# A change to a kernel

A Trainium2 kernel in Tile for eight cores. Each change is traced through the code before it is run; then its result is given, and at the end why.

## The inputs

From the reference program:

~~~python
kernel_name = 'mk_conv_preact_d2_conv_nhwc32_3b29c3'
_drawn_inputs = setup_float32
def setup_float32(seed: int = 0):
    np.random.seed(seed)
    _w = jnp.asarray
    def _rec_inputs():
        import jax
        import jax.numpy as jnp
        _gk = jax.random.key(0)
        x = -7.109e-05 + 0.9999 * jax.random.normal(jax.random.fold_in(_gk, 1), (8, 512, 512, 32), jnp.float32)
        return x
    x = _rec_inputs()
    def _L0_conv_setup():
        import jax, jax.numpy as jnp
        import numpy as np
        B, H, Wd, C = (8, 512, 512, 32)
        MODES = 32
        key = jax.random.key(0)
        k1, k2 = jax.random.split(key)
        x = jax.random.normal(k1, (B, H, Wd, C), dtype=jnp.float32)
        scale = (2.0 / (C + C)) ** 0.5
        W = jax.random.normal(k2, (MODES, MODES, C, C), dtype=jnp.float32) * scale
        return {'x': x, 'W': W}
    _L0_conv_all = _L0_conv_setup()
    _L0_conv_in = {k: v for k, v in _L0_conv_all.items() if k in ('W', )}
    del _L0_conv_all
    def _L1_conv_setup():
        import jax, jax.numpy as jnp
        import numpy as np
        from jax import lax
        K = 5
        PAD = K - 1
        PAD_L = PAD // 2
        PAD_R = PAD - PAD_L
        def _mvcnn_down(inputs, w, b):
            kernel = jnp.transpose(w[:, :, 0, :], (1, 0, 2))
            def conv_row(x):
                return lax.conv_general_dilated(x, kernel, window_strides=(1,), padding=[(PAD_L, PAD_R)], dimension_numbers=('NWC', 'WIO', 'NWC'))
            rows = jnp.transpose(inputs, (1, 0, 2, 3))
            def step(carry, row):
                x = row + carry
                r = jax.nn.relu(conv_row(x) + b)
                return (r, r)
            init = jnp.zeros_like(rows[0])
            _, out_rows = lax.scan(step, init, rows)
            return jnp.transpose(out_rows, (1, 0, 2, 3))
        key = jax.random.key(0)
        k1, k2 = jax.random.split(key)
        B, H, W, C = (16, 256, 256, 32)
        inputs = jax.random.normal(k1, (B, H, W, C), dtype=jnp.float32)
        w = jax.random.normal(k2, (C, K, 1, C), dtype=jnp.float32) * 0.05
        b = jnp.zeros((C,), dtype=jnp.float32)
        return {'inputs': inputs, 'w': w, 'b': b}
    _L1_conv_all = _L1_conv_setup()
    _L1_conv_in = {k: v for k, v in _L1_conv_all.items() if k in ('w', 'b', )}
    del _L1_conv_all
    return {
        "x": x,
        "L0_conv_W": _L0_conv_in["W"],
        "L1_conv_w": _L1_conv_in["w"],
        "L1_conv_b": _L1_conv_in["b"],
    }
def setup_float32(seed=0):
    import zlib
    import numpy as np
    out = dict(_drawn_inputs(seed))
    spreads = {'L1_conv_b': (0.0, 0.1)}
    factors = {}
    for name, (base, spread) in spreads.items():
        noise = np.random.default_rng([zlib.crc32(name.encode()), seed]).standard_normal(out[name].shape)
        drawn = base * np.exp(spread * noise) if base else spread * noise
        out[name] = jnp.asarray(drawn.astype(out[name].dtype))
    for name, factor in factors.items():
        out[name] = (out[name] * factor).astype(out[name].dtype)
    return out
def setup_inputs():
    return {k: jnp.asarray(v).astype(jnp.bfloat16) for k, v in setup_float32(0).items()}
~~~

## The kernel

This version passes the check below. Lines that stand in the diff are not repeated here, as marked.

~~~python
import numpy as np
import ml_dtypes
from concourse import mybir
import concourse.bass as bass
from concourse.libnrt import logical_to_physical_core_id, get_dma_mask_from_physical
BF = mybir.dt.bfloat16
FP = mybir.dt.float32
ALU = mybir.AluOpType
ACTF = mybir.ActivationFunctionType
# ... lines 10 to 20 stand in the diff
        "x": (("core_a", "core_b", "hbm"), None, None, None),
        "L0_conv_W": (("core_a", "core_b", "hbm"), None, None, None),
    }
def _consts():
    b16 = ml_dtypes.bfloat16
    k = np.arange(32)
    t = np.arange(512)
    ang = 2 * np.pi * ((t[:, None] * k[None, :]) % 512) / 512.0
    cos, sin = np.cos(ang), np.sin(ang)
    F = np.stack([cos, -sin], -1).reshape(4, 128, 64).transpose(1, 0, 2)
    Gre = np.stack([cos, -sin], -1)
    Gim = np.stack([sin, cos], -1)
    G = np.stack([Gre, Gim], 1).reshape(4, 128, 2, 64).transpose(1, 0, 2, 3)
    a = np.where(k == 0, 1.0, 2.0) / N
    Rt = np.concatenate([(cos * a).T, (sin * a).T], 0)
    Rt = Rt.reshape(64, 64, 2, 4).transpose(0, 2, 1, 3)
    E = np.stack([cos, -sin], -1).reshape(512, 64).T
    E2 = np.zeros((128, 2, 512))
    E2[:64, 0] = E
    E2[64:, 1] = E
    I = np.eye(128)
    c = np.arange(128) % 32
    D = (c[:, None] == c[None, :]).astype(float)
    A = (c[:, None] // 2 == c[None, :] // 2).astype(np.float32) / (2.0 * N)
    J = np.zeros((128, 64))
    J[2 * k + 1, 2 * k] = -1.0
# ... lines 47 to 60 stand in the diff
    credit = [nc.alloc_semaphore(f"credit{i}") for i in range(SLOTS)]
    csent = nc.alloc_semaphore("csent")
    stored = nc.alloc_semaphore("stored")
    dsem = tc.alloc_semaphore("dsem", fresh=True)
    keep_np, big_np, rt_np, f32_np = _consts()
    keep_d = nc.inline_tensor(keep_np, "ckeep")
    big_d = nc.inline_tensor(big_np, "cbig")
    rt_d = nc.inline_tensor(rt_np, "crt")
    f32_d = nc.inline_tensor(f32_np, "cf32")
    import contextlib
    with contextlib.ExitStack() as st:
        cpool = st.enter_context(tc.sbuf_pool(name="const", bufs=1))
        xpool = st.enter_context(tc.sbuf_pool(name="x", bufs=1))
        keep = cpool.tile([128, keep_np.shape[1]], BF, name="keep")
        E2 = keep[:, 0:1024].rearrange("p (a b) -> p a b", a=2)
# ... lines 76 to 87 stand in the diff
        for wc in range(4):
            for hc in range(4):
                xt[hc, wc] = xpool.tile([128, 4096], BF, name=f"x{hc}_{wc}")
# ... lines 91 to 130 stand in the diff
            m = get_dma_mask_from_physical(s, d)
            bits = [i for i in range(16) if m >> i & 1]
            k = (s * 4) % len(bits)
            return sum(1 << b for b in (bits + bits)[k:k + ND])
        with tc.tile_critical(name="comm", done={(dsem, 1): [ost[:], rcv[:]]}) as section:
            g.sem_inc(dsem, 1)
            for arm in g.switch_core_id(n=128):
                rank = arm.logical % 8
                chip0 = arm.logical - rank
                if rank == 0:
                    for k in range(NCH - SLOTS):
                        g.wait_ge(stored, k + 1)
                        for r in range(1, 8):
                            d = logical_to_physical_core_id(chip0 + r)
                            m = get_dma_mask_from_physical(arm.pa.phys, d)
                            g.remote_sem_update(remote_sem=credit[k % SLOTS], local_sem=csent, pid=d % 8, routing_id=arm.pa.rid, dma_engine_mask=m & -m)
                    g.wait_ge(csent, (NCH - SLOTS) * 7)
                else:
                    d = logical_to_physical_core_id(chip0)
                    m = mask_for(arm.pa.phys, d)
                    for k in range(NCH):
                        g.wait_ge(ready, k + 1)
                        if k >= SLOTS:
                            g.wait_ge(credit[k % SLOTS], k // SLOTS)
                        g.remote_dma(rcv[:, k % SLOTS, rank - 1, :], ost[:, k % RING, :], remote_sem=arrive[k % SLOTS], local_sem=sent[k % RING],
                                     pid=d % 8, routing_id=arm.pa.rid, dma_engine_mask=m)
                    for i in range(RING):
                        g.wait_ge(sent[i], ((NCH - 1 - i) // RING + 1) * ND)
        pman.__exit__(None, None, None)
        za = ACT.partition_id() >> 4
# ... lines 161 to 198 stand in the diff
                    PE.matmul(X[:, gg, :], lhsT=Z[:, ri, 4 * gg:4 * gg + 4, :].rearrange("p a b -> p (a b)"), rhs=G[:, wc, ri, :],
                              start=state["x"], stop=True, skip_group_check=True)
# ... lines 201 to 249 stand in the diff
        Yd = pdp.tile([128, 8, 32, 2], BF, name="Yd")
        Ysb = pdp.tile([64, 8, 128], BF, name="Ysb")
# ... lines 252 to 308 stand in the diff
        DVE.tensor_tensor(out=tb, in0=V[:, 4:5], in1=V[:, 5:6], op=ALU.add)
        DVE.tensor_tensor(out=vc, in0=ta, in1=tb, op=ALU.add)
# ... lines 311 to 442 stand in the diff
            if case == 0:
                with tc.manual_schedule(engines={ET.SP}):
                    dmas = {}
                    def fin(k):
                        n = SP.keepalive_nop([SP.lower_ap(rcv[:, k % SLOTS])])
                        for d in dmas[k]:
                            tc.add_manual_dep(n.ins, d.ins.name, mybir.DependencyInfo(mybir.DependencyClass.Sync, mybir.DependencyReason.DATA), reason="stored")
                        SP.sem_inc(stored, 1)
# ... lines 451 to 462 stand in the diff
~~~

## The check

Each version is built for the chip and then run in the instruction-level simulator with its race detector on. The run must end, and the outputs must be finite and agree with the reference within bounds. A version can fail by a data race, a semaphore race, a deadlock, NaN or inf, wrong values, a read of memory that it has not written, or a refusal by the build. The simulator fills memory that was never written with NaN and refuses most reads of bytes that still belong to an earlier tile. Tile gives a tile its slot at its first write; tiles of one tag take their slots in the order in which the code first writes them, while other ready work may be reordered; a deadlock over slots is found when the kernel is built.

## Change 1, to the kernel above

~~~diff
--- before.py
+++ after.py
@@ -10,11 +10,13 @@
 ET = mybir.EngineType
 H = 512
 N = 512 * 512
-NCH = 64
-RING = 3
-SLOTS = 2
+CR = 4
+NCH = H // CR
+RING = 4
+SLOTS = 5
 ND = 4
-BR = 32
+TB = 8
+DEPTH = 2
 EPS = 1e-5
 def input_shard_spec():
     return {
@@ -47,14 +49,14 @@
     J[2 * k, 2 * k + 1] = 1.0
     cb = lambda v: np.ascontiguousarray(v.reshape(v.shape[0], -1)).astype(b16)
     keep = np.concatenate([cb(E2), cb(I), np.ones((128, 128), b16)], 1)
-    return keep, np.concatenate([cb(F), cb(G), cb(D), cb(J)], 1), cb(Rt), np.concatenate([A, np.eye(128, dtype=np.float32), np.ones((128, 128), np.float32)], 1)
+    return keep, np.concatenate([cb(F), cb(G), cb(D), cb(J)], 1), cb(Rt), A
 def kernel(tc, ins, outs):
     nc = tc.nc
     x, W, cw, cbias = ins["x"], ins["L0_conv_W"], ins["L1_conv_w"], ins["L1_conv_b"]
     out = outs[0]
     PE, ACT, DVE, SP, g = nc.tensor, nc.scalar, nc.vector, nc.sync, nc.gpsimd
-    ost = nc.alloc_sbuf_tensor("ost", [128, RING, 1024], BF)
-    rcv = nc.alloc_sbuf_tensor("rcv", [128, SLOTS, 7, 1024], BF)
+    ost = nc.alloc_sbuf_tensor("ost", [128, RING, 512], BF)
+    rcv = nc.alloc_sbuf_tensor("rcv", [128, SLOTS, 7, 512], BF)
     ready = nc.alloc_semaphore("ready")
     sent = [nc.alloc_semaphore(f"sent{i}") for i in range(RING)]
     arrive = [nc.alloc_semaphore(f"arrive{i}") for i in range(SLOTS)]
@@ -76,12 +78,15 @@
         I = keep[:, 1024:1152]
         ones = keep[:, 1152:1280]
         W3 = cpool.tile([128, 3, 128], BF, name="W3")
-        kap4 = cpool.tile([128, 4, 128], BF, name="kap4")
+        kapD = cpool.tile([128, 128], BF, name="kapD")
         bb = cpool.tile([128, 1], BF, name="bb")
         bf = cpool.tile([128, 1], FP, name="bf")
         sm = [cpool.tile([128, 8], FP, name=f"sm{i}") for i in range(4)]
-        sc = [cpool.tile([128, 1], FP, name=f"sc{i}") for i in range(24)]
-        u = [cpool.tile([128, 130], BF, name=f"u{i}") for i in range(2)]
+        sct = cpool.tile([128, 24], FP, name="sct")
+        sc = [sct[:, i:i + 1] for i in range(24)]
+        hib = cpool.tile([128, 1], BF, name="hib")
+        uL = [cpool.tile([128, 76], BF, name=f"uL{i}") for i in range(2)]
+        uR = [cpool.tile([128, 76], BF, name=f"uR{i}") for i in range(2)]
         ptmp = tc.sbuf_pool(name="tmpc", bufs=1)
         xt = {}
         xv = x[0].rearrange("(hc h) w c -> hc h (w c)", h=128)
@@ -91,40 +96,45 @@
         tp_ = ptmp.__enter__()
         big = tp_.tile([128, big_np.shape[1]], BF, name="big")
         Rt = tp_.tile([64, 2, 64, 4], BF, name="Rt")
-        f32c = tp_.tile([128, 384], FP, name="f32c")
+        Agg = tp_.tile([128, 128], FP, name="Agg")
         F = big[:, 0:256].rearrange("p (a b) -> p a b", a=4)
         G = big[:, 256:768].rearrange("p (a r b) -> p a r b", a=4, r=2)
         D = big[:, 768:896]
         J = big[:, 896:960]
-        Agg, If, onesf = f32c[:, 0:128], f32c[:, 128:256], f32c[:, 256:384]
-        wq = tp_.tile([128, 160], BF, name="wq")
+        wq = W3[:].rearrange("p a b -> p (a b)")[:, 0:160]
         M3 = tp_.tile([128, 3, 128], BF, name="M3")
-        diag = tp_.tile([128, 128], FP, name="diag")
-        SP.dma_start(out=big[:], in_=big_d[:, :])
-        for wc in range(4):
-            for hc in range(4):
-                t = xt[hc, wc]
-                SP.dma_start(out=t[:], in_=xv[hc, :, wc * 4096:(wc + 1) * 4096])
+        def load(wc, hc):
+            SP.dma_start(out=xt[hc, wc][:], in_=xv[hc, :, wc * 4096:(wc + 1) * 4096])
+        pW = tc.sbuf_pool(name="pW", bufs=1, side="right")
+        Wsb = pW.__enter__().tile([128, 8, 1024], BF, name="Wsb")
         pb = tc.sbuf_pool(name="pb", bufs=1)
         pbp = pb.__enter__()
-        pW = tc.sbuf_pool(name="pW", bufs=1, side="right")
-        Wsb = pW.__enter__().tile([128, 8, 1024], BF, name="Wsb")
         XB = pbp.tile([128, 8, 32, 4, 2], BF, name="XB")
         pa = tc.sbuf_pool(name="pa", bufs=1)
         pap = pa.__enter__()
         wmine = pap.tile([128, 1024], BF, name="wmine")
+        SP.dma_start(out=big[:], in_=big_d[:, :])
+        for hc in range(4):
+            load(0, hc)
+        SP.dma_start(out=keep[:], in_=keep_d[:, :])
+        for hc in range(4):
+            load(1, hc)
         for k in range(4):
-            ACT.dma_start(out=wmine[32 * k:32 * k + 32, :].rearrange("c (x d) -> c x d", d=32), in_=W[k].rearrange("x c d -> c x d"))
-        ACT.dma_start(out=keep[:], in_=keep_d[:, :])
-        ACT.dma_start(out=f32c[:], in_=f32_d[:, :])
-        ACT.dma_start(out=Rt[:].rearrange("p a b c -> p (a b c)"), in_=rt_d[:, :])
+            SP.dma_start(out=wmine[32 * k:32 * k + 32, :].rearrange("c (x d) -> c x d", d=32), in_=W[k].rearrange("x c d -> c x d"))
         for k in range(4):
-            ACT.dma_start(out=wq[32 * k:32 * k + 32, :], in_=cw.rearrange("i k o c -> i (k o c)"))
-            ACT.dma_start(out=bb[32 * k:32 * k + 32, :], in_=cbias.rearrange("(c o) -> c o", o=1))
+            SP.dma_start(out=wq[32 * k:32 * k + 32, :], in_=cw.rearrange("i k o c -> i (k o c)"))
+            SP.dma_start(out=bb[32 * k:32 * k + 32, :], in_=cbias.rearrange("(c o) -> c o", o=1))
+        for hc in range(4):
+            load(2, hc)
+        SP.dma_start(out=Agg[:], in_=f32_d[:, :])
+        SP.dma_start(out=Rt[:].rearrange("p a b c -> p (a b c)"), in_=rt_d[:, :])
+        for hc in range(4):
+            load(3, hc)
         pman = tc.manual_schedule(engines={ET.Pool})
         pman.__enter__()
         with tc.collective(replica_groups=[list(range(8))], shared_outs=[Wsb[:]], sems=1) as cc:
             (recv,) = cc.sems
+            g.keepalive_nop([g.lower_ap(xt[3, 3][:])])
             cc.remote_dma_broadcast_einops(Wsb[:], wmine[:], remote_sem=recv, repeat="R p f -> S p R f")
             cc.wait_inc(recv, 16, acquire=[Wsb[:]])
         def mask_for(s, d):
@@ -161,38 +171,46 @@
         zs = SP.partition_id() >> 4
         pid = SP.partition_id()
         st.enter_context(tc.manual_schedule(engines={ET.PE, ET.Activation, ET.DVE}))
-        DVE.memset(XB[:].rearrange("p a b c d -> p (a b c d)"), 0.0)
         for i in range(4):
             DVE.memset(sm[i][:], 0.0)
-        for i in range(2):
-            DVE.memset(u[i][:], 0.0)
-        DVE.memset(M3[:].rearrange("p a b -> p (a b)"), 0.0)
-        DVE.tensor_copy(out=bf[:], in_=bb[:])
+        for t in uL + uR:
+            DVE.memset(t[:], 0.0)
         eps = sc[23]
-        DVE.memset(eps[:], EPS)
-        for s in (-1, 0, 1):
-            for ri in range(4):
-                for ro in range(4):
-                    k = 4 * s + ri - ro + 2
-                    if 0 <= k < 5:
-                        DVE.tensor_copy(out=M3[32 * ri:32 * ri + 32, s + 1, 32 * ro:32 * ro + 32], in_=wq[32 * ri:32 * ri + 32, 32 * k:32 * k + 32])
+        DVE.memset(eps, EPS)
+        DVE.memset(XB[:].rearrange("p a b c d -> p (a b c d)"), 0.0)
+        def build_m3():
+            DVE.memset(M3[:].rearrange("p a b -> p (a b)"), 0.0)
+            DVE.tensor_copy(out=bf[:], in_=bb[:])
+            for s in (-1, 0, 1):
+                for ri in range(4):
+                    for ro in range(4):
+                        k = 4 * s + ri - ro + 2
+                        if 0 <= k < 5:
+                            DVE.tensor_copy(out=M3[32 * ri:32 * ri + 32, s + 1, 32 * ro:32 * ro + 32], in_=wq[32 * ri:32 * ri + 32, 32 * k:32 * k + 32])
+        psX = tc.psum_pool(name="psX", bufs=1)
+        ppx = psX.__enter__()
+        X = ppx.tile([128, 8, 64], FP, name="X")
+        SS = ppx.tile([128, 1], FP, name="st")
         psA = tc.psum_pool(name="psA", bufs=1)
         pp = psA.__enter__()
-        X = pp.tile([128, 8, 64], FP, name="X")
-        SS = pp.tile([128, 1], FP, name="SS")
         state = {"ss": True, "x": True}
         def squares(wc, hc):
-            sqs = []
-            for hf in range(4):
+            res = []
+            for qt in range(4):
                 s = pap.tile([128, 1024], BF, name="sq", bufs=3)
-                src = xt[hc, wc][:, hf * 1024:(hf + 1) * 1024]
-                if (hc + hf) % 3 == 2:
+                src = xt[hc, wc][:, qt * 1024:(qt + 1) * 1024]
+                if qt == 1 or (qt == 3 and hc % 2):
                     ACT.activation(s[:], src, ACTF.Square)
                 else:
                     DVE.tensor_tensor(out=s[:], in0=src, in1=src, op=ALU.mult)
-                for j in range(8):
-                    PE.matmul(SS[:], lhsT=s[:, j * 128:(j + 1) * 128], rhs=ones[:, 0:1], start=state["ss"], stop=True, skip_group_check=True)
-                    state["ss"] = False
+                res.append(s)
+                if qt < 3:
+                    continue
+            return res
+        def ssmm(s):
+            for j in range(8):
+                PE.matmul(SS[:], lhsT=s[:, j * 128:(j + 1) * 128], rhs=ones[:, 0:1], start=state["ss"], stop=True, skip_group_check=True)
+                state["ss"] = False
         def stage2(wc, Z):
             for gg in range(8):
                 for ri in range(2):
@@ -201,49 +219,89 @@
                     state["x"] = False
         pendz = None
         for wc in range(4):
-            zt = [pp.tile([128, 8, 64], FP, name="z", bufs=5) for _ in range(4)]
+            zt = [pp.tile([128, 8, 64], FP, name="z", bufs=6) for _ in range(4)]
             for hc in range(4):
-                for c in range(32):
-                    PE.matmul(zt[c // 8][:, c % 8, :], lhsT=xt[hc, wc][:, c::32], rhs=F[:, hc, :], start=(hc == 0 and c % 8 == 0), stop=True, skip_group_check=True)
-                if pendz is not None and hc == 0:
-                    stage2(*pendz)
-                    pendz = None
-                squares(wc, hc)
-            Z = pap.tile([128, 2, 32, 32], BF, name="Zsb", bufs=1)
-            for b in range(4):
-                src = zt[b][:].rearrange("p c (k r) -> p r k c", r=2)
-                dst = Z[:, :, :, 8 * b:8 * b + 8]
-                if b % 2 == 0:
-                    ACT.copy(dst, src)
+                def zmm(c0):
+                    for c in range(c0, c0 + 8):
+                        PE.matmul(zt[c // 8][:, c % 8, :], lhsT=xt[hc, wc][:, c::32], rhs=F[:, hc, :], start=(hc == 0 and c % 8 == 0), stop=True, skip_group_check=True)
+                def sq(qt):
+                    s = pap.tile([128, 1024], BF, name="sq", bufs=3)
+                    src = xt[hc, wc][:, qt * 1024:(qt + 1) * 1024]
+                    if qt == 1 or (qt == 3 and hc % 2):
+                        ACT.activation(s[:], src, ACTF.Square)
+                    else:
+                        DVE.tensor_tensor(out=s[:], in0=src, in1=src, op=ALU.mult)
+                    return s
+                if wc == 2 and hc == 0:
+                    build_m3()
+                last = wc == 3 and hc == 3
+                sqs = [sq(0), sq(1), sq(2)]
+                zmm(0)
+                zmm(8)
+                if not last:
+                    ssmm(sqs[0])
+                    sqs.append(sq(3))
+                zmm(16)
+                if not last:
+                    ssmm(sqs[1])
+                zmm(24)
+                if last:
+                    Z = pap.tile([128, 2, 32, 32], BF, name="Zsb", bufs=1)
+                    def evac(b):
+                        src = zt[b][:].rearrange("p c (k r) -> p r k c", r=2)
+                        dst = Z[:, :, :, 8 * b:8 * b + 8]
+                        if b % 2 == 0:
+                            ACT.copy(dst, src)
+                        else:
+                            DVE.tensor_copy(out=dst, in_=src)
+                    for b in range(4):
+                        evac(b)
+                    ssmm(sqs[0])
+                    sqs.append(sq(3))
+                    ssmm(sqs[1])
+                    ssmm(sqs[2])
+                    stage2(wc, Z)
+                    ssmm(sqs[3])
                 else:
-                    DVE.tensor_copy(out=dst, in_=src)
-            pendz = (wc, Z)
-        stage2(*pendz)
+                    if pendz is not None and hc == 0:
+                        stage2(*pendz)
+                        pendz = None
+                    ssmm(sqs[2])
+                    ssmm(sqs[3])
+                    if hc == 3:
+                        Z = pap.tile([128, 2, 32, 32], BF, name="Zsb", bufs=1)
+                        for b in range(4):
+                            src = zt[b][:].rearrange("p c (k r) -> p r k c", r=2)
+                            dst = Z[:, :, :, 8 * b:8 * b + 8]
+                            if b % 2 == 0:
+                                ACT.copy(dst, src)
+                            else:
+                                DVE.tensor_copy(out=dst, in_=src)
+                        pendz = (wc, Z)
+        m1, nm1, var1, s1, is1, Nm = sc[0:6]
+        DVE.tensor_copy(out=sm[0][0:32, 1:2], in_=X[0:32, 0, 0:1])
         DVE.tensor_copy(out=sm[0][:, 0:1], in_=SS[:])
-        DVE.tensor_copy(out=sm[0][0:32, 1:2], in_=X[0:32, 0, 0:1])
-        Xs = pap.tile([128, 8, 64], FP, name="Xs")
-        ACT.copy(Xs[:], X[:])
         psA.__exit__(None, None, None)
         psB = tc.psum_pool(name="psB", bufs=1)
         pp = psB.__enter__()
-        st1 = pp.tile([128, 2], FP, name="st")
-        PE.matmul(st1[:], lhsT=Agg, rhs=sm[0][:, 0:2], start=True, stop=True)
-        m1, nm1, var1, s1, is1, Nm = [sc[i][:] for i in range(6)]
+        st1 = ppx.tile([128, 2], FP, name="st")
+        PE.matmul(st1[:], lhsT=Agg[:], rhs=sm[0][:, 0:2], start=True, stop=True)
         DVE.tensor_copy(out=m1, in_=st1[:, 1:2])
         DVE.tensor_scalar(out=nm1, in0=m1, scalar1=-1.0, scalar2=None, op0=ALU.mult)
+        DVE.scalar_tensor_tensor(out=var1, in0=m1, scalar=nm1, in1=st1[:, 0:1], op0=ALU.mult, op1=ALU.add)
+        ACT.activation(is1, var1, ACTF.Sqrt, bias=eps)
         DVE.tensor_scalar(out=Nm, in0=m1, scalar1=float(N), scalar2=None, op0=ALU.mult)
-        DVE.scalar_tensor_tensor(out=var1, in0=m1, scalar=nm1, in1=st1[:, 0:1], op0=ALU.mult, op1=ALU.add)
-        ACT.activation(is1, var1, ACTF.Sqrt, bias=eps[:])
         DVE.reciprocal(out=s1, in_=is1)
         for j in range(4):
             q = slice(32 * j, 32 * j + 32)
-            src = Xs[q].rearrange("p g (k r) -> p (g k) r", r=2)
+            src = X[q].rearrange("p g (k r) -> p (g k) r", r=2)
             dst = XB[q, :, :, j, :].rearrange("p g k r -> p (g k) r")
             if j % 2 == 0:
                 DVE.tensor_scalar(out=dst, in0=src, scalar1=s1[q], scalar2=None, op0=ALU.mult)
             else:
                 ACT.activation(dst, src, ACTF.Copy, scale=s1[q])
-        DVE.tensor_scalar(out=XB[0:32, 0, 0, 0, 0:1], in0=Xs[0:32, 0, 0:1], scalar1=Nm[0:32], scalar2=s1[0:32], op0=ALU.subtract, op1=ALU.mult)
+            if j == 0:
+                DVE.tensor_scalar(out=XB[0:32, 0, 0, 0, 0:1], in0=X[0:32, 0, 0:1], scalar1=Nm[0:32], scalar2=s1[0:32], op0=ALU.subtract, op1=ALU.mult)
         pa.__exit__(None, None, None)
         pd = tc.sbuf_pool(name="pd", bufs=1)
         pdp = pd.__enter__()
@@ -252,57 +310,86 @@
         XD = pdp.tile([128, 8, 64], BF, name="XD")
         P = pdp.tile([64, 32, 64], BF, name="P")
         junk = pdp.tile([128, 512], BF, name="junk")
-        def extract(src, dst, engs):
-            for j in range(4):
-                q = slice(32 * j, 32 * j + 32)
-                s = src[q, :, :, j, :]
-                d = dst[q].rearrange("p k (g e) -> p g k e", e=8)
-                if engs[j] == "A":
-                    ACT.copy(d, s)
-                else:
-                    DVE.tensor_copy(out=d, in_=s)
-        MX = pp.tile([128, 8, 8, 4, 8], FP, name="MX")
+        diag = pdp.tile([128, 128], FP, name="diag")
+        onesf = pdp.tile([128, 128], FP, name="onesf")
+        def extract(src, dst, g0, eng, j):
+            q = slice(32 * j, 32 * j + 32)
+            ng = src.shape[1]
+            s = src[q, :, :, j, :]
+            d = dst[q, :, 8 * g0:8 * (g0 + ng)].rearrange("p k (g e) -> p g k e", e=8)
+            if eng == "A":
+                ACT.copy(d, s)
+            else:
+                DVE.tensor_copy(out=d, in_=s)
+        def ident(hf):
+            XI = pp.tile([128, 4, 8, 4, 8], FP, name="A")
+            for gg in range(0, 4, 2):
+                PE.matmul(XI[:, gg:gg + 2].rearrange("p a b c d -> p (a b c d)"), lhsT=D,
+                          rhs=XB[:, 4 * hf + gg:4 * hf + gg + 2].rearrange("p a b c d -> p (a b c d)"), start=True, stop=True, skip_group_check=True)
+            return XI
+        Ydf = Yd[:].rearrange("p k y r -> p k (y r)")
+        XI0 = ident(0)
+        MX = pp.tile([128, 8, 8, 4, 8], FP, name="B")
         for gg in range(8):
             for kg in range(8):
                 PE.matmul(MX[:, gg, kg], lhsT=Wsb[:, gg, kg * 128:(kg + 1) * 128],
                           rhs=XB[:, gg, 4 * kg:4 * kg + 4].rearrange("p a b c -> p (a b c)"), start=True, stop=True, skip_group_check=True)
+            if gg == 3:
+                for j in range(4):
+                    extract(XI0, XD[:], 0, "A", j)
+                for j in range(4):
+                    extract(MX[:, 0:4], Ydf, 0, "DDDA"[j], j)
         pW.__exit__(None, None, None)
         pdT = tc.sbuf_pool(name="pT", bufs=1, side="right")
         T = pdT.__enter__().tile([128, 64, 128], BF, name="T")
-        extract(MX, Yd[:].rearrange("p k y r -> p k (y r)"), "ADAD")
-        Yp = pp.tile([64, 8, 128], FP, name="Yp")
+        for j in range(4):
+            extract(MX[:, 4:8], Ydf, 4, "DADA"[j], j)
+        XI1 = ident(1)
+        Yp = pp.tile([64, 8, 128], FP, name="B")
         for kg in range(8):
             PE.matmul(Yp[:, kg], lhsT=Yd[:, kg].rearrange("p y r -> p (y r)"), rhs=I, start=True, stop=True, skip_group_check=True)
-        XI = pp.tile([128, 8, 8, 4, 8], FP, name="MX")
-        for gg in range(0, 8, 2):
-            PE.matmul(XI[:, gg:gg + 2].rearrange("p a b c d -> p (a b c d)"), lhsT=D,
-                      rhs=XB[:, gg:gg + 2].rearrange("p a b c d -> p (a b c d)"), start=True, stop=True, skip_group_check=True)
         ACT.copy(Ysb[:, 0:4], Yp[:, 0:4])
         DVE.tensor_copy(out=Ysb[:, 4:8], in_=Yp[:, 4:8])
-        extract(XI, XD[:], "ADAD")
-        PP = pp.tile([64, 32, 64], FP, name="MX")
+        PP = pp.tile([64, 32, 64], FP, name="B")
         Yf = Ysb[:].rearrange("p k e -> p (k e)")
         for d in range(32):
             PE.matmul(PP[0:32, d], lhsT=Yf[:, d::32], rhs=I[0:64, 0:64], start=True, stop=True, skip_group_check=True)
             PE.matmul(PP[32:64, d], lhsT=Yf[:, d::32], rhs=J[0:64, :], start=True, stop=True, skip_group_check=True)
+        for j in range(4):
+            extract(XI1, XD[:], 4, "ADAD"[j], j)
         ACT.copy(P[:, 0:16], PP[:, 0:16])
         DVE.tensor_copy(out=P[:, 16:32], in_=PP[:, 16:32])
+        def tstage(d0, nd, tag):
+            tp = pp.tile([128, nd, 256], FP, name=tag)
+            for i in range(nd):
+                for par in range(2):
+                    PE.matmul(tp[64 * par:64 * par + 64, i], lhsT=P[:, d0 + i, :], rhs=Rt[:, par].rearrange("p a b -> p (a b)"), start=True, stop=True, skip_group_check=True)
+            for i in range(0, nd, 2):
+                dst = T[:].rearrange("p q (r d) -> p d (q r)", d=32)[:, d0 + i:d0 + i + 2]
+                if (d0 + i) % 8 == 6:
+                    DVE.tensor_copy(out=dst, in_=tp[:, i:i + 2])
+                else:
+                    ACT.copy(dst, tp[:, i:i + 2])
         y2 = Yd[:].rearrange("p k y r -> p (k y r)")
         xd2 = XD[:].rearrange("p k e -> p (k e)")
         S = sm[1]
-        DVE.scalar_tensor_tensor(out=junk[:], in0=xd2, scalar=4.0 / N, in1=y2, op0=ALU.mult, op1=ALU.mult, accum_out=S[:, 0:1])
-        DVE.scalar_tensor_tensor(out=junk[0:32, 0:64], in0=xd2[0:32, 0:64], scalar=-2.0 / N, in1=y2[0:32, 0:64], op0=ALU.mult, op1=ALU.mult, accum_out=S[0:32, 1:2])
-        DVE.scalar_tensor_tensor(out=junk[:], in0=y2, scalar=2.0 / N, in1=y2, op0=ALU.mult, op1=ALU.mult, accum_out=S[:, 2:3])
-        DVE.scalar_tensor_tensor(out=junk[0:32, 0:64], in0=y2[0:32, 0:64], scalar=-1.5 / N, in1=y2[0:32, 0:64], op0=ALU.mult, op1=ALU.mult, accum_out=S[0:32, 3:4])
+        DVE.memset(onesf[:], 1.0)
         DVE.scalar_tensor_tensor(out=S[0:32, 4:5], in0=y2[0:32, 0:1], scalar=0.5 / N, in1=y2[0:32, 0:1], op0=ALU.mult, op1=ALU.mult)
         DVE.scalar_tensor_tensor(out=S[0:32, 5:6], in0=y2[0:32, 1:2], scalar=-0.5 / N, in1=y2[0:32, 1:2], op0=ALU.mult, op1=ALU.mult)
         DVE.tensor_copy(out=S[0:32, 6:7], in_=y2[0:32, 0:1])
-        st2 = pp.tile([128, 8], FP, name="st")
-        PE.matmul(st2[:, 0:7], lhsT=Agg, rhs=S[:, 0:7], start=True, stop=True)
+        DVE.scalar_tensor_tensor(out=junk[:], in0=y2, scalar=2.0 / N, in1=y2, op0=ALU.mult, op1=ALU.mult, accum_out=S[:, 2:3])
+        DVE.scalar_tensor_tensor(out=junk[0:32, 0:64], in0=y2[0:32, 0:64], scalar=-1.5 / N, in1=y2[0:32, 0:64], op0=ALU.mult, op1=ALU.mult, accum_out=S[0:32, 3:4])
+        DVE.scalar_tensor_tensor(out=junk[:], in0=xd2, scalar=4.0 / N, in1=y2, op0=ALU.mult, op1=ALU.mult, accum_out=S[:, 0:1])
+        DVE.scalar_tensor_tensor(out=junk[0:32, 0:64], in0=xd2[0:32, 0:64], scalar=-2.0 / N, in1=y2[0:32, 0:64], op0=ALU.mult, op1=ALU.mult, accum_out=S[0:32, 1:2])
+        tstage(0, 4, "A")
+        tstage(4, 8, "B")
+        st2 = ppx.tile([128, 8], FP, name="st")
+        PE.matmul(st2[:, 0:7], lhsT=Agg[:], rhs=S[:, 0:7], start=True, stop=True)
+        tstage(12, 4, "A")
         V = sm[2]
+        va, vb, vc, m2, dm2, var2, s2, is2, bs, nbs, kap, nkap = sc[6:18]
+        ta, tb, hif = sc[18:21]
         DVE.tensor_copy(out=V[:, 0:7], in_=st2[:, 0:7])
-        va, vb, vc, m2, dm2, var2, s2, is2, bs, nbs, kap, nkap = [sc[i][:] for i in range(6, 18)]
-        ta, tb = sc[18][:], sc[19][:]
         DVE.tensor_tensor(out=va, in0=V[:, 0:1], in1=V[:, 1:2], op=ALU.add)
         DVE.scalar_tensor_tensor(out=vb, in0=va, scalar=is1, in1=var1, op0=ALU.mult, op1=ALU.add)
         DVE.tensor_tensor(out=ta, in0=V[:, 2:3], in1=V[:, 3:4], op=ALU.add)
@@ -311,132 +398,164 @@
         DVE.tensor_tensor(out=vb, in0=vb, in1=vc, op=ALU.add)
         DVE.tensor_tensor(out=dm2, in0=V[:, 6:7], in1=V[:, 6:7], op=ALU.mult)
         DVE.tensor_tensor(out=var2, in0=vb, in1=dm2, op=ALU.subtract)
+        DVE.tensor_scalar(out=var2, in0=var2, scalar1=0.0, scalar2=None, op0=ALU.max)
+        ACT.activation(is2, var2, ACTF.Sqrt, bias=eps)
         DVE.tensor_tensor(out=m2, in0=m1, in1=V[:, 6:7], op=ALU.add)
-        DVE.tensor_scalar(out=var2, in0=var2, scalar1=0.0, scalar2=None, op0=ALU.max)
-        ACT.activation(is2, var2, ACTF.Sqrt, bias=eps[:])
         DVE.reciprocal(out=s2, in_=is2)
+        DVE.tensor_scalar(out=diag[:], in0=I, scalar1=is2, scalar2=None, op0=ALU.mult)
+        inv = ppx.tile([128, 128], FP, name="st")
         DVE.tensor_tensor(out=bs, in0=bf[:], in1=is2, op=ALU.mult)
+        DVE.tensor_tensor(out=kap, in0=bs, in1=m2, op=ALU.subtract)
         DVE.tensor_scalar(out=nbs, in0=bs, scalar1=-1.0, scalar2=None, op0=ALU.mult)
-        DVE.tensor_tensor(out=kap, in0=bs, in1=m2, op=ALU.subtract)
+        tstage(16, 8, "B")
+        PE.matmul(inv[:], lhsT=onesf[:], rhs=diag[:], start=True, stop=True)
+        tstage(24, 4, "A")
+        tstage(28, 4, "B")
+        for s in range(3):
+            DVE.scalar_tensor_tensor(out=W3[:, s], in0=M3[:, s], scalar=s2, in1=inv[:], op0=ALU.mult, op1=ALU.mult)
+        vv = sm[3]
         DVE.tensor_scalar(out=nkap, in0=kap, scalar1=-1.0, scalar2=None, op0=ALU.mult)
-        hib = cpool.tile([128, 1], BF, name="hib")
-        hif = sc[20][:]
-        vv = sm[3]
         DVE.tensor_copy(out=hib[:], in_=nkap)
         DVE.tensor_copy(out=hif, in_=hib[:])
         DVE.tensor_copy(out=vv[0:32, 0:1], in_=hif[0:32])
         DVE.tensor_tensor(out=vv[32:64, 0:1], in0=nkap[32:64], in1=hif[32:64], op=ALU.subtract)
-        for a in range(4):
-            DVE.tensor_scalar(out=kap4[:, a], in0=D, scalar1=vv[:, 0:1], scalar2=None, op0=ALU.mult)
-        DVE.tensor_scalar(out=diag[:], in0=If, scalar1=is2, scalar2=None, op0=ALU.mult)
-        inv = pp.tile([128, 128], FP, name="st")
-        PE.matmul(inv[:], lhsT=onesf, rhs=diag[:], start=True, stop=True)
-        for s in range(3):
-            DVE.scalar_tensor_tensor(out=W3[:, s], in0=M3[:, s], scalar=s2, in1=inv[:], op0=ALU.mult, op1=ALU.mult)
-        psB.__exit__(None, None, None)
-        psT = tc.psum_pool(name="psT", bufs=1)
-        pp = psT.__enter__()
-        for db in range(16):
-            tp = pp.tile([128, 2, 256], FP, name="tp", bufs=6)
-            for i in range(2):
-                d = 2 * db + i
-                for par in range(2):
-                    PE.matmul(tp[64 * par:64 * par + 64, i], lhsT=P[:, d, :], rhs=Rt[:, par].rearrange("p a b -> p (a b)"), start=True, stop=True, skip_group_check=True)
-            dst = T[:].rearrange("p q (r d) -> p d (q r)", d=32)[:, 2 * db:2 * db + 2]
-            if db % 2 == 0:
-                ACT.copy(dst, tp[:])
-            else:
-                DVE.tensor_copy(out=dst, in_=tp[:])
+        DVE.tensor_scalar(out=kapD[:], in0=D, scalar1=vv[:, 0:1], scalar2=None, op0=ALU.mult)
         pd.__exit__(None, None, None)
         pb.__exit__(None, None, None)
         ptmp.__exit__(None, None, None)
-        psT.__exit__(None, None, None)
+        psB.__exit__(None, None, None)
+        psX.__exit__(None, None, None)
         xbp = st.enter_context(tc.sbuf_pool(name="xb", bufs=2))
         rrp = st.enter_context(tc.sbuf_pool(name="rr", bufs=3))
         psC = st.enter_context(tc.psum_pool(name="psC", bufs=1))
         xbs, rrs = {}, {}
-        def produce(B, a):
-            if a == 0:
-                xbs[B] = xbp.tile([128, 4, 8, 8, 16], BF, name="xb")
+        def xbtile(i):
+            if i not in xbs:
+                if i < 4:
+                    t = xbp.tile([128, 4096], BF, name="xb")
+                else:
+                    t = xpool.tile([128, 4096], BF, name=f"x0_{i % 4}")
+                xbs[i] = t[:].rearrange("p (c a h w) -> p c a h w", c=8, a=4, h=4)
+            return xbs[i]
+        def xrow(h, w0, w1):
+            return xbtile(h // 32)[:, (h % 32) // 4, :, h % 4, w0:w1].rearrange("p a w -> p w a")
+        def produce(row0, nr, early=False):
+            nw = 512 // nr
+            hc, ho = row0 // 128, row0 % 128
+            fs = []
+            n = 0
+            for a in range(4):
+                for w0 in range(0, 32, nw):
+                    cell = {}
+                    def mm(kind, i, a=a, w0=w0, cell=cell):
+                        def f():
+                            if "t" not in cell:
+                                cell["t"] = psC.tile([128, nw, nr], FP, name="pr", bufs=2)
+                            q = (w0 + i) * 4 + a
+                            if kind == 0:
+                                PE.matmul(cell["t"][:, i], lhsT=xt[hc, q // 32][:, (q % 32) * 128:(q % 32 + 1) * 128],
+                                          rhs=I[:, ho:ho + nr], start=(i == 0), stop=True, skip_group_check=True)
+                            else:
+                                PE.matmul(cell["t"][:, i], lhsT=T[:, q // 2, :], rhs=E2[:, q % 2, row0:row0 + nr], start=False, stop=True, skip_group_check=True)
+                        return f
+                    def ev(a=a, w0=w0, cell=cell, n=n):
+                        for o in range(0, nr, 32):
+                            m = min(nr, 32)
+                            c0 = ((row0 + o) % 32) // 4
+                            dst = xbtile((row0 + o) // 32)[:, c0:c0 + m // 4, a, :, w0:w0 + nw].rearrange("p c h w -> p w c h")
+                            src = cell["t"][:, :, o:o + m].rearrange("p w (c h) -> p w c h", h=4)
+                            if early and n % 2:
+                                DVE.tensor_scalar(out=dst, in0=src, scalar1=kap, scalar2=None, op0=ALU.add)
+                            else:
+                                ACT.activation(dst, src, ACTF.Identity, bias=kap)
+                    fs += [mm(0, i) for i in range(nw)] + [mm(1, i) for i in range(nw)] + [ev]
+                    n += 1
+            return fs
+        def outwork(k):
             cell = {}
-            def mm(kind, wg):
-                def f():
-                    if "t" not in cell:
-                        cell["t"] = psC.tile([128, 16, 32], FP, name="pr", bufs=2)
-                    q = wg * 8 + a
-                    if kind == 0:
-                        PE.matmul(cell["t"][:, wg], lhsT=xt[B // 4, q // 32][:, (q % 32) * 128:(q % 32 + 1) * 128],
-                                  rhs=I[:, (B % 4) * 32:(B % 4) * 32 + 32], start=(wg == 0), stop=True, skip_group_check=True)
-                    else:
-                        PE.matmul(cell["t"][:, wg], lhsT=T[:, q // 2, :], rhs=E2[:, q % 2, B * 32:B * 32 + 32], start=False, stop=True, skip_group_check=True)
-                return f
+            def kap_mm():
+                cell["t"] = psC.tile([128, 4, 128], FP, name="ob", bufs=2)
+                rhs = kapD[:].unsqueeze(1).to_broadcast([128, 4, 128])
+                PE.matmul(cell["t"][:], lhsT=ones, rhs=rhs, start=True, stop=True, skip_group_check=True)
+            fs = [kap_mm]
+            xc = xbtile(k // 8)[:, k % 8]
+            rc = rrs[k]
+            for a in range(4):
+                def f(a=a):
+                    PE.matmul(cell["t"][:, a], lhsT=rc[:, a].rearrange("p h w -> p (h w)"), rhs=I, start=False, stop=True, skip_group_check=True)
+                def f2(a=a):
+                    PE.matmul(cell["t"][:, a], lhsT=xc[:, a].rearrange("p h w -> p (h w)"), rhs=I, start=False, stop=True, skip_group_check=True)
+                fs += [f2, f]
             def ev():
-                dst = xbs[B][:, :, a].rearrange("p c h w -> p w c h")
-                ACT.activation(dst, cell["t"][:].rearrange("p w (c h) -> p w c h", h=8), ACTF.Identity, bias=kap)
-            return [mm(0, w) for w in range(16)] + [mm(1, w) for w in range(16)] + [ev]
-        def outwork(k):
-            B, ch = k // 4, k % 4
-            fs = []
-            for half in range(2):
-                cell = {}
-                def kap_mm(cell=cell):
-                    cell["t"] = psC.tile([128, 4, 128], FP, name="ob", bufs=3)
-                    PE.matmul(cell["t"][:].rearrange("p a b -> p (a b)"), lhsT=ones, rhs=kap4[:].rearrange("p a b -> p (a b)"), start=True, stop=True, skip_group_check=True)
-                fs.append(kap_mm)
-                for a4 in range(4):
-                    a = half * 4 + a4
-                    def f(cell=cell, a4=a4, a=a):
-                        PE.matmul(cell["t"][:, a4], lhsT=rrs[k][:, a], rhs=I, start=False, stop=True, skip_group_check=True)
-                        PE.matmul(cell["t"][:, a4], lhsT=xbs[B][:, ch, a].rearrange("p h w -> p (h w)"), rhs=I, start=False, stop=True, skip_group_check=True)
-                    fs.append(f)
-                def ev(cell=cell, half=half):
-                    if half == 0 and k >= RING:
-                        ACT.wait_ge(sent[k % RING], za + (k // RING) * ND)
-                    i_ = ACT.copy(ost[:, k % RING, half * 512:half * 512 + 512], cell["t"][:].rearrange("p a b -> p (a b)"))
-                    tc.declare_no_dep(i_.ins, section, reason="slot semaphores order the ring")
-                    tc.add_to_no_dep_group("ostw", i_.ins)
-                    if half == 1:
-                        n_ = ACT.keepalive_nop([ACT.lower_ap(ost[:, k % RING, :])])
-                        tc.declare_no_dep(n_.ins, section, reason="slot semaphores order the ring")
-                        ACT.sem_inc(ready, 1)
-                fs.append(ev)
-            return fs
-        for a in range(8):
-            for f in produce(0, a):
-                f()
-        DVE.tensor_scalar(out=u[0][:, 1:129].rearrange("p (w a) -> p w a", a=8), in0=xbs[0][:, 0, :, 0, :].rearrange("p a w -> p w a"),
-                          scalar1=bs, scalar2=None, op0=ALU.subtract)
-        work = []
-        outq = []
+                if k >= RING:
+                    ACT.wait_ge(sent[k % RING], za + (k // RING) * ND)
+                i_ = ACT.copy(ost[:, k % RING, :], cell["t"][:].rearrange("p a b -> p (a b)"))
+                tc.declare_no_dep(i_.ins, section, reason="slot semaphores order the ring")
+                tc.add_to_no_dep_group("ostw", i_.ins)
+                n_ = ACT.keepalive_nop([ACT.lower_ap(ost[:, k % RING, :])])
+                tc.declare_no_dep(n_.ins, section, reason="slot semaphores order the ring")
+                ACT.sem_inc(ready, 1)
+            return fs + [ev]
+        units = [(0, 32)] + [(r, 32) for r in (32, 64, 96)] + [(r, 64) for r in range(128, 512, 64)]
+        span = [None, (0, 31), (38, 63), (70, 95), (98, 127)] + [(r, r + 62) for r in range(128, 448, 64)]
+        for f in produce(0, 32, early=True):
+            f()
+        for t, w0, w1, o in ((uL[0], 0, 18, 1), (uR[0], 14, 32, 2)):
+            DVE.tensor_scalar(out=t[:, o:o + 72].rearrange("p (w a) -> p w a", a=4), in0=xrow(0, w0, w1), scalar1=bs, scalar2=None, op0=ALU.subtract)
+        work, outq, ui = [], [], 1
+        wend = 0
+        ps = None
         for h in range(H):
-            B, rb = h // 32, h % 32
-            k, hh = h // 8, h % 8
-            ps = psC.tile([128, 128], FP, name="ps", bufs=3)
+            j, k, hh, jj = h % TB, h // CR, h % CR, h % 2
+            n = 4 * (-(-(71 - j) // 4))
+            cu, nx = h % 2, (h + 1) % 2
+            if jj == 0:
+                ps = psC.tile([128, 2, 512], FP, name="ps", bufs=2)
+            def fill(part):
+                nonlocal work, outq
+                if ui_ready():
+                    pass
+                c = 0
+                m = -(-len(outq) // max(1, 2 * (3 - hh) + 2 - part))
+                for f in outq[:m]:
+                    f()
+                del outq[:m]
+                if work:
+                    m = -(-len(work) // max(1, 2 * (wend - h) + 2 - part))
+                    for f in work[:m]:
+                        f()
+                    del work[:m]
+            def ui_ready():
+                return False
+            if ui < len(units) and span[ui][0] == h:
+                assert not work
+                work, wend = produce(*units[ui]), span[ui][1]
+                ui += 1
             for s in range(3):
-                PE.matmul(ps[:], lhsT=W3[:, s], rhs=u[h % 2][:, s:s + 128], start=(s == 0), stop=(s == 2))
+                PE.matmul(ps[:, 0, jj * 80 + 8:jj * 80 + 8 + n], lhsT=W3[:, s], rhs=uL[cu][:, s:s + n], start=(s == 0), stop=(s == 2), skip_group_check=True)
+            fill(0)
+            for s in range(3):
+                PE.matmul(ps[:, 1, jj * 80 + 72 - n:jj * 80 + 72], lhsT=W3[:, s], rhs=uR[cu][:, 73 - n + s:73 + s], start=(s == 0), stop=(s == 2), skip_group_check=True)
             if h + 1 < H:
-                h1 = h + 1
-                DVE.scalar_tensor_tensor(out=u[h1 % 2][:, 1:129].rearrange("p (w a) -> p w a", a=8), in0=ps[:].rearrange("p (w a) -> p w a", a=8),
-                                         scalar=nbs, in1=xbs[h1 // 32][:, (h1 % 32) // 8, :, h1 % 8, :].rearrange("p a w -> p w a"),
-                                         op0=ALU.max, op1=ALU.add)
+                def step(dst, src, w0, w1):
+                    DVE.scalar_tensor_tensor(out=dst.rearrange("p (w a) -> p w a", a=4), in0=src.rearrange("p (w a) -> p w a", a=4), scalar=nbs,
+                                             in1=xrow(h + 1, w0, w1), op0=ALU.max, op1=ALU.add)
+                pj = jj * 80
+                step(uL[nx][:, 1:1 + n], ps[:, 0, pj + 8:pj + 8 + n], 0, n // 4)
+                if j == TB - 1:
+                    step(uR[nx][:, 2:10], ps[:, 0, pj + 64:pj + 72], 14, 16)
+                    step(uL[nx][:, 65:73], ps[:, 1, pj + 8:pj + 16], 16, 18)
+                step(uR[nx][:, 74 - n:74], ps[:, 1, pj + 72 - n:pj + 72], 32 - n // 4, 32)
             if hh == 0:
-                rrs[k] = rrp.tile([128, 8, 128], BF, name="rr")
-            ACT.activation(rrs[k][:].rearrange("p a (h w) -> p h w a", h=8)[:, hh], ps[:].rearrange("p (w a) -> p w a", a=8), ACTF.Relu, bias=bf[:], scale=s2)
-            if outq:
-                n = -(-len(outq) // max(1, 4 - hh % 4)) if hh >= 4 else 3
-                for f in outq[:n]:
-                    f()
-                del outq[:n]
-            if rb == 4 and B + 1 < 16:
-                for a in range(8):
-                    work += produce(B + 1, a)
-            if work:
-                n = -(-len(work) // max(1, 31 - rb))
-                for f in work[:n]:
-                    f()
-                del work[:n]
-            if hh == 7:
-                outq += outwork(k)
+                rrs[k] = rrp.tile([128, 4, 4, 32], BF, name="rr")
+            if jj == 1:
+                for r in range(2):
+                    ACT.activation(rrs[k][:].rearrange("p a h (b w) -> p h b w a", b=2)[:, hh - 1 + r], ps[:, :, r * 80 + 8:r * 80 + 72].rearrange("p b (w a) -> p b w a", a=4),
+                                   ACTF.Relu, bias=bf[:], scale=s2)
+            fill(1)
+            if hh == 3:
+                assert not outq
+                outq = outwork(k)
         for f in outq:
             f()
         for case in tc.Switch({ET.SP: pid != 0}, 2):
@@ -451,12 +570,13 @@
                         SP.sem_inc(sent[k % RING], ND)
                     for k in range(NCH):
                         SP.wait_ge(ready, zs + (k + 1))
-                        d0 = SP.dma_start(out=out[0, k * 8:k * 8 + 8].flatten().rearrange("(p f) -> p f", p=128), in_=ost[:, k % RING, :])
+                        d0 = SP.dma_start(out=out[0, k * CR:k * CR + CR].flatten().rearrange("(p f) -> p f", p=128), in_=ost[:, k % RING, :])
                         tc.declare_no_dep(d0.ins, group="ostw", reason="slot semaphores order the ring")
                         SP.wait_ge(arrive[k % SLOTS], zs + (k // SLOTS + 1) * ND * 7)
-                        d = SP.dma_start(out=out[1:8, k * 8:k * 8 + 8].rearrange("b h w c -> b (h w c)").rearrange("b (p f) -> p b f", p=128), in_=rcv[:, k % SLOTS])
+                        d = SP.dma_start(out=out[1:8, k * CR:k * CR + CR].rearrange("b h w c -> b (h w c)").rearrange("b (p f) -> p b f", p=128), in_=rcv[:, k % SLOTS])
                         dmas[k] = (d0, d)
-                        if k >= 1:
-                            fin(k - 1)
-                    fin(NCH - 1)
+                        if k >= DEPTH:
+                            fin(k - DEPTH)
+                    for k in range(NCH - DEPTH, NCH):
+                        fin(k)
         pdT.__exit__(None, None, None)
~~~

### Trace

1. The hunks, in order.
 - Constants: NCH 64 to 128 chunks of CR=4 rows, RING 4, SLOTS 5, DEPTH 2, TB 8. `ost`, `rcv` chunk width 1024 to 512.
 - `_consts`: f32 constant reduced to A.
 - Const pool: `kapD`, `sct`, `uL`, `uR`, early `hib`; `wq` becomes a view of W3.
 - Loads: all on SP in a new order; pW opened before pb; a Pool nop on `xt[3, 3]` before the broadcast.
 - Phase A: `build_m3`, pool psX (X, "st"), z bufs 6, squares interleaved.
 - Phase B: X read straight from PSUM; tags "A" and "B"; `tstage`; `diag` and `onesf` in pd.
 - Phase C: `xbtile` (xb slots for i<4, then x0_* tags), `produce(row0, nr)`, units and spans, two-sided row step, `fill`, `outwork` per 4 rows.
 - SP tail: `fin` delayed by DEPTH.

2. SBUF in phase A, bytes per partition, padded to 32. ost 4096, rcv 35840, x 131072, const 2560+768+256+32+32+128+96+32+320+320=4544, tmpc 1920+1024+512+768=4224, XB 4096, Wsb 16384, pa 2048+6144+4096=12288. The sum is 212544; the usable figure is about 212,800. It fits by about 300. Phase C: 39936+131072+4544+T 16384+xb 16384+rr 3072=211392, which fits. pd is 10240, below pa.

3. PSUM banks. psX 2 + z 6 = 8. psX 2 + "A" 2 (4 KiB) + "B" 4 (8 KiB) = 8. psC: pr 2, ob 2, ps two banks times 2 = 4, total 8. All fit.

4. Does a phase A or B tag deadlock? sq has 3 slots: `sq(3)` follows `ssmm(sqs[0])` in the text, and the next hc starts after all four `ssmm`, also in the `last` branch. "B" goes MX, Yp, PP, tstage(4,8), (16,8), (28,4); each one's readers are issued before the next one's first matmul. "A" goes XI0, XI1, tstage 0, 12, 24, likewise. "st" goes SS, st1, st2, inv, each read before the next is written. No cycle.

5. `wq` inside W3: the four DMAs write columns 0:160 of every partition group; `build_m3` at wc=2 reads them; the W3 rewrite comes after M3 is complete. The readers precede the overwriting in DVE order, so this closes.

6. Row-step widths. j=0: n=72; left writes bank 0 columns 8:80, right bank 1 columns 0:72. j=7: n=64; columns 8:72 in both banks. jj=1 is shifted by 80, so rows do not overlap. A `start` on the second row clears bits only; the PSUM page of the Trainium skill says data stays, and the earlier group is already finished.

7. Chunk semaphores. On core 0, ACT at k>=4 waits `sent[k % 4]` for (k//4)*4, raised by `fin(k-4)` at SP iteration k-2, which needs `ready` k-1. That is reached earlier on ACT. Credits start at k=5, after `stored` k-4, with fin two iterations behind. Totals: `sent[i]` reaches 32*4=128, as the final wait asks. No cycle.

8. Reuse of x0_* tags. `xbtile(8)` and `(9)` reuse x0_0 and x0_1 at h=192, while outwork k=47 still reads `xbtile(5)`. outq has 10 items; takes per fill are 2,2,1,1,1,1,1,1, so `f2` for a=3 (index 7) goes out in fill(1) of h=194. The unit's work has 272 items at 3 per fill; its first `ev` is index 16, in fill(1) of h=194, and `fill` runs outq before work. The read is issued first. xb2 at h=38 and xb3 at h=70 come after outwork k=7 (by 35) and k=15 (by 67). Closed.

9. Is each row of xb written before the step reads it? The step at h reads `in1=xrow(h + 1, w0, w1)`. Order within a trip: left matmuls, `fill(0)`, right matmuls, steps, relu, `fill(1)`. Unit 1 is (32, 32) with span (0, 31). nr=32 gives nw=16 and 4*2=8 groups of 16+16+1, 264 items. The take is ceil(len / (2*(31-h)+2-part)).
 - h=0: 264/64 takes 5, leaving 259; 259/63 takes 5, leaving 254.
 - After 8 fills 224 remain over a divisor of 56, exactly 4 each from there on.
 - h=31, part 0: 8 remain, divisor 2, 4 go. Part 1: the last 4 go.
 The last four are three `mm(1, i)` and the `ev` of a=3, w0=16. That `ev` writes `xbtile(1)[:, 0:8, 3, :, 16:32]`.

10. Does the step at h=31 need those bytes? j=31%8=7, n=64. It reads `xrow(32, 0, 16)`, `xrow(32, 14, 16)`, `xrow(32, 16, 18)` and `xrow(32, 16, 32)`. xrow(32) is `xbtile(1)[:, 0, :, 0, w0:w1]` over all four a, so a=3 at w 16 to 31 is included. These DVE reads are issued before `fill(1)` issues the `ev`. DVE is under `manual_schedule`, and dependencies follow program order, so the ACT write becomes a write after the read. Nothing has written those bytes of xb1.

11. What the bytes hold: xb1 lies in the second xb slot, over space left by tmpc, pb and pd tiles after their exits. Its a=3, w 16:32 part is either another tile's old data or never written. The old code paced by `31-rb` and emptied the queue at rb=30, one row earlier; the 64-row spans end at r+62, also one row early. Spans (38,63), (70,95) and (98,127) repeat the late finish, for rows 64, 96 and 128.

12. Weighing. The order in steps 9 and 10 is fixed by the text, so the fault occurs on every schedule, at h=31. Space, slots and semaphores close. The forecast is a refused read of bytes in xb1 that its tile has not yet written; NaN or wrong values would be the result if the read went through.

Verdict before the run: it reads memory that it has not written, or goes out of bounds (chance of passing: 6 in 100).

### Result

The version read memory that it had not written, or went out of bounds.

~~~text
concourse.bass_interp.WorkerFailure: Worker process crashed during simulation: 2 (exit code 1), 3 (exit code 1), 4 (exit code 1), 5 (exit code 1), 6 (exit code 1), 7 (exit code 1), 8 (exit code 1)
Worker 2 raised RuntimeError: Attempt to read data for sbuf tensor xb_60959 (id: 124) accessed memory that's potentially conflicting with
- Yd_60304 (line 308, id: 114)
(The other workers' errors are in this exception's `raised`, and on stderr.)
~~~

## Trying a fix

Steps 9 to 11 found this fault: `xb_60959` fits `xbtile(1)`, whose row 32 is read at h=31 before the last `ev`, over bytes that worker 2's message still gives to `Yd_60304`. Ending all four late spans one row earlier puts each `ev` before its reader.

~~~diff
--- before.py
+++ after.py
@@ -498,5 +498,5 @@
             return fs + [ev]
         units = [(0, 32)] + [(r, 32) for r in (32, 64, 96)] + [(r, 64) for r in range(128, 512, 64)]
-        span = [None, (0, 31), (38, 63), (70, 95), (98, 127)] + [(r, r + 62) for r in range(128, 448, 64)]
+        span = [None, (0, 30), (38, 62), (70, 94), (98, 126)] + [(r, r + 62) for r in range(128, 448, 64)]
         for f in produce(0, 32, early=True):
             f()
~~~

Each of the four units now empties `work` in `fill(1)` one row before the step that reads its first row: at h=30, 62, 94 and 126. Starts are unchanged, so slot reuse and both assertions still hold; no space or semaphore total moves. The denser queue leaves PE, ACT and DVE program order acyclic. The remaining risk is a later fault, such as wrong values from the two-sided row step or a race in the deeper ring, which the early stop hid. Chance of passing: 81 in 100.

The patched version passed the check.

The pass confirms the four new span ends, run together; none was tested alone, and the patched version was not run on a chip. It cures the fault: each unit's last `ev` now comes a row earlier, before the step that reads its first row. It gives up one row of spreading for each of the four units and keeps the rest of the change. The spans ending at `r + 62` already finish a row early.

## Why change 1 failed

Rule, from the code: a unit must be emptied before the step that reads its first row is issued. The step at h reads `xrow(h + 1, w0, w1)` and is issued after `fill(0)` and before `fill(1)` of that row. The pacing issues a unit's last item in `fill(1)` of row `wend`, so `wend` must be an earlier row than that step's. In the version before the change the divisor `31-rb` emptied the queue at rb=30, so the last `ev` came before the step at rb=31.

A chip would be harmed (not run): issue order puts the read first, so it takes old `Yd` values.

The trace in hindsight. The forecast was right, by the real cause; steps 9 and 10 decided it. Step 11 has a false detail: xb1 "over space left by tmpc, pb and pd tiles". Counted from the start of tmpc, tmpc ends at byte 4224 and xb1 starts at 8192, so tmpc is not under it. pb reaches only 128 bytes in; if pools lay out tiles in the order of the `tile()` calls, the bytes read at a=3, w 16 to 31 are 8992 to 9024, inside `Yd` at 8320 to 9344. The other late spans named in step 11, (38,63), (70,95) and (98,127), are changed in the patched version too. Its pass also agrees with steps 2 to 8 on space, slots and semaphores, for the simulator only.

To carry over. When work is paced out over loop trips, run the last trip by hand: find which trip issues the final write, and whether a read of the next row in that same trip is issued before it.
